# A change to a kernel

A Trainium2 kernel in raw Bass. Each change is traced through the code before it is run; then its result is given, and at the end why.

## The inputs

The reference program's inputs, by name, type and shape:

~~~text
L0_attn_a_x: float32 [8, 512, 128]
L0_attn_a_Wqkv: float32 [3072, 128]
L0_attn_a_bqkv: float32 [3072]
L0_attn_a_Wout: float32 [128, 1024]
L0_attn_a_bout: float32 [128]
L0_attn_a_rel_k_emb: float32 [129, 64]
L0_attn_a_rel_v_emb: float32 [129, 64]
L0_attn_a_alphas_raw: float32 [3, 16]
L0_attn_b_W_in: float32 [296, 128]
L0_attn_b_conv_w: float32 [160, 1, 4]
L0_attn_b_conv_b: float32 [160]
L0_attn_b_dt_bias: float32 [8]
L0_attn_b_A_log: float32 [8]
L0_attn_b_Dskip: float32 [8]
L0_attn_b_ln_w: float32 [256]
L0_attn_b_ln_b: float32 [256]
L0_attn_b_W_out: float32 [128, 256]
L0_ffn_wg: float32 [128, 8]
L0_ffn_W: float32 [8, 128, 128]
L0_ffn_b: float32 [8, 128]
~~~

## The kernel

This version passes the check below. Parts that the changes do not touch are left out, as marked.

~~~python
from contextlib import ExitStack
import concourse.bass as bass
import concourse.mybir as mybir
from concourse.alu_op_type import AluOpType as ALU
F32 = mybir.dt.float32
ACT = mybir.ActivationFunctionType
AX = mybir.AxisListType
P = 128
B, N, D = 8, 512, 128
NT = N // P
TILES = B * NT
EPS = 1e-5
H, DH, ORDER = 16, 64, 3
# ... lines 14 to 29 left out
class Namespace:
    pass
# ... lines 32 to 34 left out
def bcast(ap, dims):
    return bass.AP(ap.tensor, ap.offset, [list(ap.ap[0])] + [list(d) for d in dims])
def two_at_a_time(eng, count, body, with_half=False):
    for k in range(2):
        body(k, k, True, *([0] if with_half else []))
    with eng.Fori(1, count // 2) as g:
# ... lines 41 to 126 stand in the diff
        sem(f"{tag}_{n}") for n in ("stats", "merged", "vareps", "rstd", "scaled", "turned", "kept", "products"))
    return s
def group_buffers(sb):
    w = Namespace()
    w.stats = sb("group_stats", [P, GROUPS, 4, 6])
    w.mv = sb("group_mean_var", [P, GROUPS, 4, 2])
    w.vareps = sb("group_vareps", [P, GROUPS, 4])
    w.rstd = sb("group_rstd", [P, GROUPS, 4])
    w.mhalf = sb("group_mhalf", [P, 4])
    w.xn = sb("group_xn", [P, 2, 4 * D])
    return w
def group_stats(nc, dve, s, w, X, i):
    for c in range(4):
        last = nc.vector.bn_stats(w.stats[:, i, c, :], X[:, (i * 4 + c) * D:(i * 4 + c + 1) * D])
    last.then_inc(s.stats, 1)
    dve.wait_ge(s.stats, i + 1)
    for c in range(4):
        last = nc.vector.bn_aggr(w.mv[:, i, c, :], w.stats[:, i, c, :])
    last.then_inc(s.merged, 1)
    dve.wait_ge(s.merged, i + 1)
    nc.vector.tensor_scalar(w.vareps[:, i, :], w.mv[:, i, :, 1], EPS, None, ALU.add).then_inc(s.vareps, 1)
def group_rstd(nc, pool, s, w, i):
    pool.wait_ge(s.vareps, i + 1)
    nc.gpsimd.tensor_tensor(w.rstd[:, i, :], w.vareps[:, i, :], w.mhalf[:, :], ALU.pow).then_inc(s.rstd, 1)
def group_scale(nc, dve, s, w, X, i, xn):
    dve.wait_ge(s.rstd, i + 1)
    for c in range(4):
        last = nc.vector.tensor_scalar(xn[:, c * D:(c + 1) * D], X[:, (i * 4 + c) * D:(i * 4 + c + 1) * D],
                                       w.mv[:, i, c, 0:1], w.rstd[:, i, c:c + 1], ALU.subtract, ALU.mult)
    last.then_inc(s.scaled, 1)
def group_turn(nc, pe, s, i, xn, bank, ident, banks=2):
    pe.wait_ge(s.scaled, i + 1)
    if i >= banks:
        pe.wait_ge(s.kept, i + 1 - banks)
    for c in range(4):
        last = nc.tensor.transpose(bank[:, c * P:(c + 1) * P], xn[:, c * D:(c + 1) * D], ident[:, :])
    last.then_inc(s.turned, 1)
def group_keep(nc, act, s, i, bank, XNT):
    act.wait_ge(s.turned, i + 1)
    nc.scalar.activation(XNT[:, i * 4 * P:(i + 1) * 4 * P], bank[:, :], ACT.Copy).then_inc(s.kept, 1)
def group_products(nc, pe, s, i, W, XNT, bank):
    pe.wait_ge(s.kept, i + 1)
    for t in range(4 * i, 4 * i + 4):
        last = nc.tensor.matmul(bank[:, t * 8:(t + 1) * 8], XNT[:, t * P:(t + 1) * P], W, start=True, stop=True)
    last.then_inc(s.products, 1)
def set_up(nc, sem, sb, ps, a, k, t, wr, r, gs, gw, x_in):
    q_in, o_in, w_in, cleared, consts, turned, kept, chain, masks = (
        sem(f"setup_{n}") for n in ("q_in", "o_in", "w_in", "cleared", "consts", "turned", "kept", "chain", "masks"))
# ... lines 175 to 190 left out
    with nc.Block() as block:
        @block.sync
        def _(sp):
# ... lines 194 to 210 left out
            sp.dma_start(k.bout[:, :], a["bout"].rearrange("(o n) -> o n", o=1)
                         .to_broadcast([P, D])).then_inc(w_in, 16)
# ... lines 213 to 215 left out
            for q in range(2):
                rows = bass.AP(t.p_dram[q], P + RECT, [[2 * PITCH, P], [PITCH, 2], [1, P]])
                sp.dma_start(rows, zeros[:, 0:2 * P].rearrange("p (h c) -> p h c", h=2)).then_inc(cleared, 16)
                sp.dma_start(bass.AP(t.p_dram[q], 0, [[P, 1], [1, P]]), zeros[0:1, 0:P]).then_inc(cleared, 16)
# ... lines 220 to 224 left out
        def _(pool):
            nc.gpsimd.memset(zeros[:, :], 0.0).then_inc(consts, 1)
            nc.gpsimd.memset(k.ident[:, :], 0.0)
            nc.gpsimd.memset(anti[:, :], 0.0).then_inc(consts, 1)
            pool.wait_ge(consts, 2)
            nc.gpsimd.affine_select(out=k.ident[:, :], in_=k.ident[:, :], compare_op=ALU.not_equal, fill=1.0,
                                    base=0, pattern=[[-1, P]], channel_multiplier=1)
            nc.gpsimd.affine_select(out=anti[:, :], in_=anti[:, :], compare_op=ALU.not_equal, fill=1.0,
                                    base=-(P - 1), pattern=[[1, P]], channel_multiplier=1).then_inc(consts, 1)
            group_rstd(nc, pool, gs, gw, 0)
            pool.wait_ge(masks, 1)
            for m, base in ((r.before, 0), (r.upto, 1)):
                nc.gpsimd.affine_select(out=m[:, :], in_=m[:, :], compare_op=ALU.is_gt, fill=0.0,
                                        base=base, pattern=[[1, P]], channel_multiplier=-1)
            nc.gpsimd.affine_select(out=r.after[:, :], in_=r.after[:, :], compare_op=ALU.is_gt, fill=0.0,
                                    base=0, pattern=[[-1, P]], channel_multiplier=1)
        @block.scalar
        def _(act):
            act.dma_start(wqkv[:, :, :], a["Wqkv"].rearrange("(c p) d -> p c d", p=P)).then_inc(q_in, 16)
            act.dma_start(wout[:, :], a["Wout"]).then_inc(o_in, 16)
            group_keep(nc, act, gs, 0, ps[7], k.XNT)
            act.wait_ge(w_in, 16 * LOADS)
            nc.scalar.activation(al1[:, :], al[:, :], ACT.Exp, scale=-1.0).then_inc(chain, 1)
            for g in range(8):
                act.wait_ge(turned, g + 1)
                which, half = divmod(g, 2)
                if which < 3:
                    to = t.TJ[:, 4 * half:4 * half + 4, which * P:(which + 1) * P]
                else:
                    to = t.TO[:, 4 * half:4 * half + 4, 0:P]
                nc.scalar.activation(to, ps[g % 4][:, :].rearrange("p (c n) -> p c n", c=4), ACT.Copy).then_inc(kept, 1)
        @block.tensor
        def _(pe):
            pe.wait_ge(consts, 3)
            group_turn(nc, pe, gs, 0, gw.xn[:, 0, :], ps[7], k.ident)
            pe.wait_ge(q_in, 16)
            for g in range(8):
                if g >= 4:
                    pe.wait_ge(kept, g - 3)
                if g == 6:
                    pe.wait_ge(o_in, 16)
                for c in range(4):
                    src = wqkv[:, g * 4 + c, :] if g < 6 else wout[:, ((g - 6) * 4 + c) * P:((g - 6) * 4 + c + 1) * P]
                    last = nc.tensor.transpose(ps[g % 4][:, c * P:(c + 1) * P], src, k.ident[:, :])
                last.then_inc(turned, 1)
            pe.wait_ge(w_in, 16 * LOADS)
            nc.tensor.transpose(ps[4][:, 0:3 * PAIRS], bqkv[:, :], k.ident[0:3 * PAIRS, 0:3 * PAIRS])
            nc.tensor.transpose(ps[5][:, 0:P], relk[:, :], anti[:, :])
            nc.tensor.matmul(ps[6][:, 0:DH], anti[:, :], relv[:, :], start=True, stop=True).then_inc(turned, 1)
        @block.vector
        def _(dve):
# ... lines 276 to 319 left out
class Slots:
# ... lines 321 to 326 left out
    def back(self, slots):
# ... lines 328 to 354 left out
def attention(nc, sem, sb, ps, k, t, first, x_in, gs, gw, wr, r, loaded, load):
    s = Namespace()
    rest_turned, rest_kept, rest_exp = (sem(f"rest_{n}") for n in ("turned", "kept", "exp"))
# ... lines 358 to 390 left out
    s.out_added = sem("att_out_added")
# ... lines 392 to 438 left out
    with nc.Block() as block:
        @block.sync
        def _(sp):
            def body(z, par):
# ... lines 443 to 492 left out
        def _(pe):
            def body(z, par):
                T = z.T
                old, av, prev = z.iteration(-3), z.iteration(-2), z.iteration(-1)
                cur, nxt = z.iteration(0), z.iteration(1)
# ... lines 498 to 551 left out
                if m and m[1] < 3:
                    it, step, mpar, _ = m
# ... lines 554 to 631 left out
                if m and m[1] < 3:
                    it, step, mpar, _ = m
# ... lines 634 to 663 left out
        def _(act):
            def body(z, par):
# ... lines 666 to 668 left out
                if m:
                    it, step, mpar, pair = m
                    act.wait_ge(s.mixed, it * ORDER + step)
                    summed, turned = {1: (it * 5 - 3, it * 2), 2: (it * 5 - 1, it * 2 + 1),
# ... lines 673 to 714 left out
                if m and m[1] < 3:
                    it, step, mpar, _ = m
# ... lines 717 to 801 left out
        def _(dve):
# ... lines 803 to 811 left out
            def body(z, par):
# ... lines 813 to 843 left out
                for rnd in range(4):
                    for h in range(2):
                        kept, shortened = known(dve, 2 * n + h + 1, 6 * n + (rnd - 1) * 2 + h + 1)
# ... lines 847 to 873 left out
        def _(pool):
# ... lines 875 to 882 left out
            def body(z, par):
                m = mixing(z, par)
                if m:
                    it, step, mpar, pair = m
                    alpha = t.TO[:, pair, O_AL + step - 1:O_AL + step]
                    made, before = known(pool, it * ORDER + step, it * 5 + 2 * step - 3)
# ... lines 889 to 893 left out
                    else:
                        pool.wait_ge(s.res_chain, before)
                    nc.gpsimd.tensor_scalar((res if step == 1 else tmp)[:, :],
                                            mixed[(mpar + step - 1) % 2][:, :], alpha, 1.0,
                                            ALU.mult, ALU.mult).then_inc(s.res_chain, 1)
                    if step > 1:
                        pool.wait_ge(s.res_chain, it * 5 + 2 * step - 2)
                        nc.gpsimd.tensor_tensor(res[:, :], res[:, :], tmp[:, :], ALU.add).then_inc(s.res_chain, 1)
                if z.T == 2 and (old := z.iteration(-3)) is not None:
                    pool.wait_ge(s.out_kept, old + 1)
                    if not early(old):
                        pool.wait_ge(s.out_added, old)
                    Xb = k.X[:, tokens(old)]
                    nc.gpsimd.tensor_tensor(Xb, outs[:, :], Xb, ALU.add).then_inc(s.out_added, 1)
                if c := z.back(3):
                    it, Tc, n = c
                    q = Tc % 2
                    found, used, before = known(pool, 6 * n + 6, 2 * n - 2, 2 * n)
# ... lines 912 to 918 left out
                    nc.gpsimd.tensor_scalar(neg[q][:, :, :], ends, -1.0, 0.0, ALU.mult, ALU.add).then_inc(s.negated, 1)
                    pool.wait_ge(s.negated, turned_over)
                    if not early(before):
                        pool.wait_ge(s.masked, before)
                    for h in range(2):
                        nc.gpsimd.tensor_scalar(cut[:, h, :], sc[Tc][:, h, :], neg[q][:, h, 1:2], STEEP,
                                                ALU.add, ALU.mult).then_inc(s.compared, 1)
# ... lines 926 to 929 left out
                    for h in range(2):
                        pool.wait_ge(s.cut, 2 * n + h + 1)
                        nc.gpsimd.tensor_tensor(sc[Tc][:, h, :], sc[Tc][:, h, :], cut[:, h, :],
                                                ALU.add).then_inc(s.masked, 1)
# ... lines 934 to 936 left out
                if y := z.back(4):
# ... lines 938 to 940 left out
                    for h in range(2):
                        row = t.prob[Ty][:, h, HALF:HALF + N]
                        nc.gpsimd.tensor_scalar(row, row, inv[Ty][:, h:h + 1], 1.0,
                                                ALU.mult, ALU.mult).then_inc(s.probs, 1)
# ... lines 945 to 948 left out
E, CAP = 8, TILES * P // 8
HALF_IN = 128
MH, MP, MS = 8, 16, 16
# ... lines 952 to 963 left out
def load_rest(nc, sp, loaded, a, w, r, part):
# ... lines 965 to 982 left out
    elif part == 3:
        sp.dma_start(w.out[:, :], a["b_W_out"]).then_inc(loaded, 16)
        sp.dma_start(r.wg[:, :], a["f_wg"]).then_inc(loaded, 16)
# ... lines 986 to 993 left out
    elif part == 6:
        sp.dma_start(r.cbb[SECOND:SECOND + MS, :], cb[P + MS:P + 2 * MS, :]).then_inc(loaded, 16)
        everywhere(r.dtb[:, :], a["b_dt_bias"])
        everywhere(w.alog[:, :], a["b_A_log"])
    elif part == 7:
        everywhere(r.dskip[:, :], a["b_Dskip"])
# ... lines 1000 to 1027 stand in the diff
    b.score = sb(f"{tag}_score", [P, n8])
    b.mask = sb(f"{tag}_mask", [P, n8])
    b.loc = sb(f"{tag}_loc", [P, n8])
    b.keep = sb(f"{tag}_keep", [P, n8])
    b.gate8 = sb(f"{tag}_gate8", [P, n8])
    b.prev = sb(f"{tag}_prev", [P, n8])
# ... lines 1034 to 1044 left out
    def v3(x):
        return x[:, :].rearrange("p (t e) -> p t e", e=E)
    def over(x):
        return bcast(x[:, :], [[1, TILES], [0, E]])
# ... lines 1049 to 1056 stand in the diff
        @block.scalar
        def _(act):
            act.wait_ge(ex_done, 1)
            nc.scalar.activation(b.exp[:, :], b.diff[:, :], ACT.Exp).then_inc(ex_done, 1)
        @block.vector
        def _(dve):
            chain = [0]
            def link(ins):
# ... lines 1065 to 1076 stand in the diff
            link(nc.vector.tensor_tensor(v3(b.score), v3(b.same), bcast(r.rank[:, :], [[0, TILES], [1, E]]), ALU.mult))
            link(nc.vector.tensor_reduce(out=b.best[:, :], in_=v3(b.score), axis=AX.X, op=ALU.max))
            nc.vector.tensor_tensor(v3(b.mask), v3(b.score), over(b.best), ALU.is_equal).then_inc(step, 1)
            dve.wait_ge(ex_done, 2)
            link(nc.vector.tensor_reduce(out=b.total[:, :], in_=v3(b.exp), axis=AX.X, op=ALU.add))
# ... lines 1082 to 1095 left out
    with nc.Block() as block:
        if out is not None:
            @block.sync
            def _(sp):
                for i in range(GROUPS):
                    sp.wait_ge(stream_added, i + 1)
                    sp.dma_start(out[i, :, :].rearrange("(t p) d -> p t d", p=P),
                                 k.X[:, i * 512:(i + 1) * 512].rearrange("p (t d) -> p t d", d=D)).then_inc(out_stored, 16)
                sp.wait_ge(out_stored, 16 * GROUPS)
        @block.tensor
        def _(pe):
# ... lines 1107 to 1141 left out
        def _(act):
            for i in range(GROUPS):
# ... lines 1144 to 1147 left out
                nc.scalar.activation(gt[par][:, :], GT[0:E, :], ACT.Copy).then_inc(g_kept, 1)
# ... lines 1149 to 1165 left out
        def _(dve):
            def stats(i):
                dve.wait_ge(stream_added, i + 1)
                group_stats(nc, dve, follow, gw, k.X, i)
            def scale(i):
                if i >= 2:
                    dve.wait_ge(follow.turned, i - 1)
                group_scale(nc, dve, follow, gw, k.X, i, gw.xn[:, i % 2, :])
            for i in range(GROUPS):
                par = i % 2
                for c in range(4):
# ... lines 1177 to 1188 left out
                    if c == 0:
                        X4 = k.X[:, i * 512:(i + 1) * 512]
                        dve.wait_ge(bias_made, i + 1)
                        nc.vector.tensor_tensor(X4, BIAS[:, :], X4, ALU.add).then_inc(bias_added, 1)
# ... lines 1193 to 1200 left out
        def _(pool):
            for i in range(GROUPS):
                par = i % 2
                four = sums[par][:, :, :].rearrange("p t (e f) -> p t e f", e=4)
                pool.wait_ge(summed, i * 4 + 4)
                if i:
                    pool.wait_ge(stream_added, i)
                nc.gpsimd.tensor_tensor(two_sums[:, :, :, :], four[:, :, 0:2, :], four[:, :, 2:4, :],
                                        ALU.add).then_inc(tree, 1)
                pool.wait_ge(tree, i * 2 + 1)
                nc.gpsimd.tensor_tensor(one_sum[:, :, :], two_sums[:, :, 0, :], two_sums[:, :, 1, :],
                                        ALU.add).then_inc(tree, 1)
                pool.wait_ge(tree, i * 2 + 2)
                pool.wait_ge(bias_added, i + 1)
                X4 = k.X[:, i * 512:(i + 1) * 512].rearrange("p (t f) -> p t f", t=4)
# ... lines 1216 to 1222 stand in the diff
    step, e_done, sums, dt_chain = S("step"), S("exp"), S("sums"), S("dt_chain")
    n8 = TILES * MH
    b = Namespace()
    b.raw = sb("mixer_raw", [P, n8])
    b.v = sb("mixer_v", [P, n8])
    b.neg = sb("mixer_neg", [P, n8])
# ... lines 1229 to 1235 left out
    with nc.Block() as block:
        @block.tensor
        def _(pe):
            pe.wait_ge(step, 2)
            nc.tensor.matmul(ps[4][:, 0:n8], r.after[:, :], b.a[:, :], start=True, stop=True)
            nc.tensor.matmul(ps[5][:, 0:n8], r.upto[:, :], b.a[:, :], start=True, stop=True)
            nc.tensor.matmul(ps[6][:, 0:n8], r.ones[:, :], b.a[:, :], start=True, stop=True).then_inc(sums, 1)
        @block.scalar
        def _(act):
            act.wait_ge(step, 1)
            nc.scalar.activation(b.e[:, :], b.neg[:, :], ACT.Exp).then_inc(e_done, 1)
            act.wait_ge(e_done, 1)
            nc.scalar.activation(b.log[:, :], b.e[:, :], ACT.Ln, bias=1.0).then_inc(e_done, 1)
            act.wait_ge(sums, 1)
            for bank, to in ((ps[4], b.to_end), (ps[5], b.from_start), (ps[6], b.whole)):
                nc.scalar.activation(to[:, :], bank[:, 0:n8], ACT.Exp).then_inc(e_done, 1)
        @block.vector
        def _(dve):
            dve.wait_ge(made.products, GROUPS)
            nc.vector.tensor_copy(b.raw[:, :], ps[7][:, 0:n8]).then_inc(raw_kept, 1)
            dve.wait_ge(raw_kept, 1)
            v3, raw3 = (x[:, :].rearrange("p (t e) -> p t e", e=MH) for x in (b.v, b.raw))
            nc.vector.tensor_tensor(v3, raw3, bcast(r.dtb[:, :], [[0, TILES], [1, MH]]), ALU.add).then_inc(dt_chain, 1)
            dve.wait_ge(dt_chain, 1)
            nc.vector.scalar_tensor_tensor(out=b.neg[:, :], in0=b.v[:, :], scalar=-1.0, in1=b.v[:, :],
                                           op0=ALU.mult, op1=ALU.min).then_inc(step, 1)
            dve.wait_ge(e_done, 2)
            nc.vector.scalar_tensor_tensor(out=b.dt[:, :], in0=b.v[:, :], scalar=0.0, in1=b.log[:, :],
                                           op0=ALU.max, op1=ALU.add).then_inc(dt_chain, 1)
            dve.wait_ge(dt_chain, 2)
            nc.vector.tensor_tensor(b.a[:, :].rearrange("p (t e) -> p t e", e=MH),
                                    b.dt[:, :].rearrange("p (t e) -> p t e", e=MH),
                                    bcast(r.A[:, :], [[0, TILES], [1, MH]]), ALU.mult).then_inc(step, 1)
# ... lines 1269 to 1271 left out
    m.conv_in = S("conv_in")
# ... lines 1273 to 1275 left out
    m.turned = S("turned")
    m.turned_used = S("turned_used")
# ... lines 1278 to 1284 left out
    m.var = S("var")
    m.rstd = S("rstd")
    m.scaled = S("scaled")
    m.yn_turned = S("yn_turned")
    m.yt_kept = S("yt_kept")
    m.out_made = S("out_made")
# ... lines 1291 to 1296 stand in the diff
    bp = sb("mixer_conv_bc", [2 * SECOND, PAD + N])
    cx = [sb(f"mixer_sum_x{q}", [P, N]) for q in range(2)]
    cb = [sb(f"mixer_sum_bc{q}", [2 * SECOND, N]) for q in range(2)]
    tx, hx = sb("mixer_tanh_x", [P, N]), sb("mixer_half_x", [P, N])
# ... lines 1301 to 1314 left out
    st, st2 = sb("mixer_state", [MS, MH, MP]), sb("mixer_state_decayed", [MS, MH, MP])
# ... lines 1316 to 1318 left out
    w.mean2 = sb("mixer_n_mean2", [P, NT])
    w.mean = sb("mixer_n_mean", [P, NT])
    w.diff = sb("mixer_n_diff", [P, NT])
    w.diff2 = sb("mixer_n_diff2", [P, NT])
    w.var2 = sb("mixer_n_var2", [P, NT])
    w.var = sb("mixer_n_var", [P, NT])
    w.vareps = sb("mixer_n_vareps", [P, NT])
    w.rstd = sb("mixer_n_rstd", [P, NT])
    w.mhalf = sb("mixer_n_mhalf", [P, NT])
    T1, DF, Y, O = ps[3], ps[4:6], ps[6], ps[7]
    PX, PB, PZ = ps[0], ps[1], ps[2]
    CONV_LINKS, CHUNK_LINKS = 2 * (CONV - 1), 4 * NT + 3
# ... lines 1331 to 1342 stand in the diff
            return i + 1, i, i - 1
        return tuple(x if 0 <= x < B else None for x in (i + 1, i, i - 1))
    with nc.Block() as block:
        @block.sync
        def _(sp):
            def body(i, par, first):
                at, used = known(sp, i * N, (i - 1) * 3)
                if not first:
                    sp.wait_ge(m.projected, used)
                sp.dma_start(xs[par][:, :], k.XNT[:, bass.ds(at, N)]).then_inc(xs_in[par], 16)
            two_at_a_time(sp, B, body)
        @block.tensor
        def _(pe):
            def first_half(j, par, c):
# ... lines 1357 to 1359 left out
                    pe.wait_ge(m.exps, t)
                for h in range(MH):
                    last = nc.tensor.matmul(DF[h // 4][:, (h % 4) * P:(h % 4 + 1) * P], al[q][:, h, :], r.upto[:, :],
                                            start=True, stop=True)
# ... lines 1364 to 1369 stand in the diff
                nc.tensor.transpose(T1[:, P:P + MS], bs[par][:, cols], k.ident[0:MS, 0:MS])
                nc.tensor.matmul(T1[:, 2 * P:3 * P], bs[par][:, cols], cs[par][:, cols],
                                 start=True, stop=True).then_inc(m.turned, 1)
            def second_half(j, par, c):
                t, q, cols = j * NT + c, c % 2, slice(c * P, (c + 1) * P)
# ... lines 1375 to 1379 left out
                nc.tensor.matmul(Y[:, P:2 * P], cs[par][:, cols], st[:, :, :].rearrange("n h p -> n (h p)"),
                                 start=True, stop=True)
                nc.tensor.matmul(Y[0:MS, 2 * P:3 * P], bt[q][:, :], xd[q][:, :, :].rearrange("s h p -> s (h p)"),
                                 start=True, stop=True).then_inc(m.y_made, 1)
            def projections(j, par, pairs):
# ... lines 1385 to 1390 stand in the diff
                                 start=True, stop=True).then_inc(m.projected, 1)
                for c in range(NT):
                    last = nc.tensor.matmul(PZ[:, c * P:(c + 1) * P], xs[par][:, c * P:(c + 1) * P], r.win[:, 0:P],
                                            start=True, stop=True)
                last.then_inc(m.projected, 1)
            def turn_normed(j, c):
                t = j * NT + c
                pe.wait_ge(m.scaled, t + 1)
                if not early(t):
                    pe.wait_ge(m.out_added, t)
# ... lines 1401 to 1408 left out
                last.then_inc(m.out_made, 1)
            def body(i, par, pairs):
                front, cur, back = stages(i)
# ... lines 1412 to 1417 stand in the diff
                    if cur is not None:
                        second_half(cur, par, c)
                    if back is not None:
                        turn_normed(back, c)
                    if cur is not None and c + 2 < NT:
# ... lines 1423 to 1428 stand in the diff
            def decays(j, c):
                t, q = j * NT + c, c % 2
                act.wait_ge(m.diffs, t + 1)
# ... lines 1432 to 1437 left out
            def projected(j, par):
# ... lines 1439 to 1441 left out
                nc.scalar.activation(xp[:, PAD:], PX[:, :], ACT.Copy).then_inc(m.conv_in, 1)
                act.wait_ge(m.projected, j * 3 + 2)
                nc.scalar.activation(bp[:, PAD:], PB[0:2 * SECOND, :], ACT.Copy).then_inc(m.conv_in, 1)
                act.wait_ge(m.projected, j * 3 + 3)
                if not early(j - 1):
                    act.wait_ge(m.scaled, (j - 1) * NT)
                nc.scalar.activation(yz[par][:, :, HALF_IN:], PZ[:, :].rearrange("p (c e) -> p c e", c=NT),
                                     ACT.Copy).then_inc(m.conv_in, 1)
            def squash(j):
                for of, to, half, bias, n in ((cx, tx, hx, r.cbx2, 1), (cb, tb, hb, r.cbb2, 2)):
# ... lines 1452 to 1455 left out
                    nc.scalar.activation(half[:, :], of[1][:, :], ACT.Identity, bias=bias[:, :],
                                         scale=0.5).then_inc(m.squashed, 1)
            def keep_turned(j, c):
# ... lines 1459 to 1462 left out
                for e in range(2):
                    last = nc.scalar.activation(yt[:, e, :], O[:, e * P:(e + 1) * P], ACT.Identity,
                                                scale=r.lnw[:, e:e + 1], bias=r.lnb[:, e:e + 1])
                last.then_inc(m.yt_kept, 1)
            def body(i, par, pairs):
                front, cur, back = stages(i)
# ... lines 1469 to 1474 stand in the diff
                    if back is not None:
                        keep_turned(back, c)
                    if cur is not None:
                        decays(cur, c + 2)
                if front is not None:
                    squash(front)
# ... lines 1481 to 1486 stand in the diff
            def spread(j, c):
                t, q = j * NT + c, c % 2
                if not early(t - 1):
                    pool.wait_ge(m.diffs, t - 1)
                nc.gpsimd.tensor_tensor(al[q][:, :, :], bcast(r.after[:, :], [[0, MH], [1, P]]),
                                        b.a[:, bass.ds(t * MH, MH)].unsqueeze(2).to_broadcast([P, MH, P]),
                                        ALU.mult).then_inc(m.spread, 1)
            def body(i, par, pairs):
                front, cur, back = stages(i)
                if cur is not None:
                    spread(cur, 2)
                    spread(cur, 3)
                if front is not None:
                    spread(front, 0)
                    spread(front, 1)
# ... lines 1502 to 1507 stand in the diff
            nc.vector.memset(w.mhalf[:, :], -0.5)
            nc.vector.memset(xp[:, 0:PAD], 0.0)
            nc.vector.memset(bp[:, 0:PAD], 0.0).then_inc(m.padded, 1)
            dve.wait_ge(m.padded, 1)
            def convolution(j):
                at = {}
                count = 0
                for tap in range(CONV):
                    for which, src, acc, weight in (("x", xp, cx, r.cwx), ("bc", bp, cb, r.cwb)):
                        if tap == 0:
                            dve.wait_ge(m.conv_in, j * 3 + (1 if which == "x" else 2))
                            done = nc.vector.tensor_scalar(acc[0][:, :], src[:, 0:N], weight[:, 0:1], None, ALU.mult)
                        else:
                            dve.wait_ge(m.conv_link, j * CONV_LINKS + at[which])
                            done = nc.vector.scalar_tensor_tensor(
                                out=acc[tap % 2][:, :], in0=src[:, tap:tap + N], scalar=weight[:, tap:tap + 1],
                                in1=acc[1 - tap % 2][:, :], op0=ALU.mult, op1=ALU.add)
                        if tap < CONV - 1:
                            count += 1
                            at[which] = count
                            done.then_inc(m.conv_link, 1)
                        else:
                            done.then_inc(m.conv_out, 1)
            def silu(j, par):
                dve.wait_ge(m.squashed, j * 2 + 1)
                nc.vector.scalar_tensor_tensor(out=xc[par][:, :], in0=tx[:, :], scalar=1.0, in1=hx[:, :],
                                               op0=ALU.add, op1=ALU.mult).then_inc(m.silu, 1)
                dve.wait_ge(m.squashed, j * 2 + 2)
                nc.vector.scalar_tensor_tensor(out=bs[par][:, :], in0=tb[0:MS, :], scalar=1.0, in1=hb[0:MS, :],
                                               op0=ALU.add, op1=ALU.mult).then_inc(m.silu, 1)
                nc.vector.scalar_tensor_tensor(out=cs[par][:, :], in0=tb[SECOND:SECOND + MS, :], scalar=1.0,
                                               in1=hb[SECOND:SECOND + MS, :],
                                               op0=ALU.add, op1=ALU.mult).then_inc(m.silu, 1)
            def body(i, par, pairs):
                front, cur, back = stages(i)
# ... lines 1543 to 1547 left out
                def before(c):
                    t, q = cur * NT + c, c % 2
                    dve.wait_ge(m.turned, t + 1)
# ... lines 1551 to 1554 left out
                    nc.vector.tensor_tensor(yz[par][:, c, 0:HALF_IN].rearrange("p (h w) -> p h w", h=MH), xrows,
                                            r.dskip[:, :].unsqueeze(2).to_broadcast([P, MH, MP]),
                                            ALU.mult).then_inc(m.turned_used, 1)
# ... lines 1558 to 1564 left out
                def behind(c):
# ... lines 1566 to 1575 left out
                    nc.vector.tensor_tensor(st[:, :, :], Y[0:MS, 2 * P:3 * P].rearrange("n (h w) -> n h w", h=MH),
                                            st2[:, :, :], ALU.add).then_inc(m.y_used, 1)
# ... lines 1578 to 1580 left out
                def into_stream(c):
# ... lines 1582 to 1584 left out
                    nc.vector.tensor_tensor(Xc, O[:, 2 * P:3 * P], Xc, ALU.add).then_inc(m.out_added, 1)
# ... lines 1586 to 1598 left out
                if cur is not None:
                    dve.wait_ge(m.link, n)
                    dve.wait_ge(m.conv_in, cur * 3 + 3)
# ... lines 1602 to 1611 left out
                    n = link(nc.vector.tensor_scalar(w.var[:, :], w.var2[:, :], 0.5 / HALF_IN, EPS, ALU.mult, ALU.add))
                    dve.wait_ge(m.link, n)
                    nc.vector.scalar_tensor_tensor(out=w.vareps[:, :], in0=w.diff2[:, :], scalar=0.25, in1=w.var[:, :],
                                                   op0=ALU.mult, op1=ALU.add).then_inc(m.var, 1)
                    if links[0] != CHUNK_LINKS:
# ... lines 1617 to 1622 stand in the diff
                    dve.wait_ge(m.rstd, cur + 1)
                    if not early(cur):
                        dve.wait_ge(m.yn_turned, cur * NT)
# ... lines 1626 to 1654 stand in the diff
            return outer.enter_context(nc.semaphore(name))
        def allocate(ctx):
            return lambda name, shape: ctx.enter_context(nc.sbuf_tensor(name, shape, F32))
        ps = [outer.enter_context(nc.psum_tensor(f"bank{q}", [P, 512], F32)) for q in range(8)]
        k = Namespace()
        keep = allocate(outer)
        k.X = keep("stream", [P, TILES * D])
        k.XNT = keep("stream_normed_t", [P, TILES * P])
# ... lines 1663 to 1670 stand in the diff
        r.cwx = keep("rest_cwx", [P, CONV])
        r.cwb = keep("rest_cwb", [2 * SECOND, CONV])
        r.cbx = keep("rest_cbx", [P, 1])
        r.cbb = keep("rest_cbb", [2 * SECOND, 1])
        r.dtb = keep("rest_dtb", [P, MH])
# ... lines 1676 to 1679 left out
        r.before = keep("rest_before", [P, P])
        r.upto = keep("rest_upto", [P, P])
        r.after = keep("rest_after", [P, P])
# ... lines 1683 to 1688 left out
        r.cbb2 = keep("rest_cbb2", [2 * SECOND, 1])
        r.A = keep("rest_A", [P, MH])
        r.alog_e = keep("a_log_exp", [P, MH])
        wr = rest_rows(keep)
        gw = group_buffers(keep)
# ... lines 1694 to 1699 stand in the diff
            load_rest(nc, sp, rest_loaded, a, wr, r, part)
        with ExitStack() as ctx:
            sb = allocate(ctx)
            t = Namespace()
# ... lines 1704 to 1714 left out
            with ExitStack() as ctx2:
                set_up(nc, sem, allocate(ctx2), ps, a, k, t, wr, r, norm1, gw, x_in)
            attention(nc, sem, sb, ps, k, t, norm1, x_in, norm2, gw, wr, r, rest_loaded, load)
        with ExitStack() as ctx:
# ... lines 1719 to 1728 stand in the diff
    from concourse import mybir as _mybir
    from concourse.bass_utils import run_bass_kernel_spmd as _run
    nc = _bacc.Bacc("TRN2", target_bir_lowering=False, num_devices=1)
# ... lines 1732 to 1741 left out
~~~

## The check

Each version is built for the chip and then run in the instruction-level simulator with its race detector on. The run must end, and the outputs must be finite and agree with the reference within bounds. A version can fail by a data race, a semaphore race, a deadlock, NaN or inf, wrong values, a read of memory that it has not written, or a refusal by the build. The simulator fills memory that was never written with NaN and refuses most reads of bytes that still belong to an earlier tile.

## Change 1, to the kernel above

~~~diff
--- before.py
+++ after.py
@@ -41,86 +41,6 @@
         for k in range(2):
             body(g * 2 + k, k, False, *([g] if with_half else []))
 GROUPS = TILES // 4
-def norm_sems(sem, tag):
-    s = Namespace()
-    s.before = 0
-    s.stats, s.chain, s.var, s.rstd = (sem(f"{tag}_{n}") for n in ("stats", "chain", "var", "rstd"))
-    s.scaled, s.transposed, s.stored = (sem(f"{tag}_{n}") for n in ("scaled", "transposed", "stored"))
-    return s
-def norm_buffers(sb, tag):
-    w = Namespace()
-    w.stats = sb(f"{tag}_stats", [P, TILES * 6])
-    w.mean2 = sb(f"{tag}_mean2", [P, TILES])
-    w.diff = sb(f"{tag}_diff", [P, TILES])
-    w.diff2 = sb(f"{tag}_diff2", [P, TILES])
-    w.var2 = sb(f"{tag}_var2", [P, TILES])
-    w.mean = sb(f"{tag}_mean", [P, TILES])
-    w.var = sb(f"{tag}_var", [P, TILES])
-    w.vareps = sb(f"{tag}_vareps", [P, TILES])
-    w.rstd = sb(f"{tag}_rstd", [P, TILES])
-    w.mhalf = sb(f"{tag}_mhalf", [P, TILES])
-    w.xn = sb(f"{tag}_xn", [P, 2, 4 * D])
-    return w
-NORM_PARTS = 2
-PART = TILES // NORM_PARTS
-def norm_vector(nc, dve, s, w, X):
-    nc.vector.memset(w.mhalf[:, :], -0.5)
-    st = w.stats[:, :].rearrange("p (t s) -> p t s", s=6)
-    steps = PART // 8
-    for part in range(NORM_PARTS):
-        r = slice(part * PART, (part + 1) * PART)
-        with dve.Fori(part * steps, (part + 1) * steps) as g:
-            for k in range(8):
-                last = nc.vector.bn_stats(w.stats[:, bass.ds(g * 48 + k * 6, 6)], X[:, bass.ds((g * 8 + k) * D, D)])
-            last.then_inc(s.stats, 1)
-        dve.wait_ge(s.stats, s.before * NORM_PARTS * steps + (part + 1) * steps)
-        nc.vector.tensor_tensor(w.mean2[:, r], st[:, r, 1], st[:, r, 4], ALU.add)
-        nc.vector.tensor_tensor(w.diff[:, r], st[:, r, 1], st[:, r, 4], ALU.subtract)
-        nc.vector.tensor_tensor(w.var2[:, r], st[:, r, 2], st[:, r, 5], ALU.add).then_inc(s.chain, 1)
-        dve.wait_ge(s.chain, 2 * (s.before * NORM_PARTS + part) + 1)
-        nc.vector.tensor_tensor(w.diff2[:, r], w.diff[:, r], w.diff[:, r], ALU.mult)
-        nc.vector.tensor_scalar(w.mean[:, r], w.mean2[:, r], 0.5, None, ALU.mult)
-        nc.vector.tensor_scalar(w.var[:, r], w.var2[:, r], 1.0 / D, EPS, ALU.mult, ALU.add).then_inc(s.chain, 1)
-        dve.wait_ge(s.chain, 2 * (s.before * NORM_PARTS + part) + 2)
-        nc.vector.scalar_tensor_tensor(out=w.vareps[:, r], in0=w.diff2[:, r], scalar=0.25, in1=w.var[:, r],
-                                       op0=ALU.mult, op1=ALU.add).then_inc(s.var, 1)
-    def scale(i, par, first):
-        if not first:
-            dve.wait_ge(s.transposed, s.before * GROUPS + i - 1)
-        for k in range(4):
-            last = nc.vector.tensor_scalar(w.xn[:, par, k * D:(k + 1) * D],
-                                           X[:, bass.ds((i * 4 + k) * D, D)],
-                                           w.mean[:, bass.ds(i * 4 + k, 1)], w.rstd[:, bass.ds(i * 4 + k, 1)],
-                                           ALU.subtract, ALU.mult)
-        last.then_inc(s.scaled, 1)
-    of_part = PART // 4
-    dve.wait_ge(s.rstd, s.before * NORM_PARTS + 1)
-    for i in range(of_part):
-        scale(i, i % 2, i < 2)
-    dve.wait_ge(s.rstd, (s.before + 1) * NORM_PARTS)
-    with dve.Fori(of_part // 2, GROUPS // 2) as g:
-        for k in range(2):
-            scale(g * 2 + k, k, False)
-def norm_gpsimd(nc, pool, s, w):
-    for part in range(NORM_PARTS):
-        r = slice(part * PART, (part + 1) * PART)
-        pool.wait_ge(s.var, s.before * NORM_PARTS + part + 1)
-        nc.gpsimd.tensor_tensor(w.rstd[:, r], w.vareps[:, r], w.mhalf[:, r], ALU.pow).then_inc(s.rstd, 1)
-def norm_tensor(nc, pe, s, w, banks, ident):
-    def transpose(i, par, first):
-        pe.wait_ge(s.scaled, s.before * GROUPS + i + 1)
-        if not first:
-            pe.wait_ge(s.stored, s.before * GROUPS + i - 1)
-        for k in range(4):
-            last = nc.tensor.transpose(banks[par][:, k * P:(k + 1) * P], w.xn[:, par, k * D:(k + 1) * D],
-                                       ident[:, :])
-        last.then_inc(s.transposed, 1)
-    two_at_a_time(pe, GROUPS, transpose)
-def norm_scalar(nc, act, s, banks, XNT):
-    def store(i, par, first):
-        act.wait_ge(s.transposed, s.before * GROUPS + i + 1)
-        nc.scalar.activation(XNT[:, bass.ds(i * 4 * P, 4 * P)], banks[par][:, :], ACT.Copy).then_inc(s.stored, 1)
-    two_at_a_time(act, GROUPS, store)
 def group_sems(sem, tag):
     s = Namespace()
     s.stats, s.merged, s.vareps, s.rstd, s.scaled, s.turned, s.kept, s.products = (
@@ -1000,28 +920,17 @@
         with few(reason="256 values each, once"):
             sp.dma_start(r.lnw[:, :], a["b_ln_w"].rearrange("(c p) -> p c", p=P)).then_inc(loaded, 16)
             sp.dma_start(r.lnb[:, :], a["b_ln_b"].rearrange("(c p) -> p c", p=P)).then_inc(loaded, 16)
-def eight_sems(sem, tag):
-    s = Namespace()
-    s.made, s.stored = (sem(f"{tag}_{n}") for n in ("made", "stored"))
-    return s
-def eight_tensor(nc, pe, s, W, XNT, bank):
-    for t in range(TILES):
-        last = nc.tensor.matmul(bank[:, t * 8:(t + 1) * 8], XNT[:, t * P:(t + 1) * P], W, start=True, stop=True)
-    last.then_inc(s.made, 1)
-def eight_vector(nc, dve, s, OUT, bank):
-    dve.wait_ge(s.made, 1)
-    nc.vector.tensor_copy(OUT[:, :], bank[:, 0:TILES * 8]).then_inc(s.stored, 1)
-def experts(nc, sem, sb, ps, k, r, tag, made=None, follow=None, gw=None, out=None):
+def experts(nc, sem, sb, ps, k, r, tag, made=None, follow=None, gw=None, out=None, logits=None):
     def S(n):
         return sem(f"{tag}_{n}")
-    g = eight_sems(sem, f"{tag}_logits")
+    logit_kept = S("logit_kept")
     step, ex_done, counted, gates = S("step"), S("exp"), S("counted"), S("gates")
     g_turned, g_kept, bias_made, bias_added = (S(n) for n in ("g_turned", "g_kept", "bias_made", "bias_added"))
     near_made, far_made, far_scaled, out_stored = (S(n) for n in ("near_made", "far_made", "far_scaled", "out_stored"))
     summed, tree, stream_added = (S(n) for n in ("summed", "tree", "stream_added"))
     n8 = TILES * E
     b = Namespace()
-    b.logit = sb(f"{tag}_logit", [P, n8])
+    b.logit = sb(f"{tag}_logit", [P, n8]) if logits is None else logits
     b.diff = sb(f"{tag}_diff", [P, n8])
     b.exp = sb(f"{tag}_exp", [P, n8])
     b.same = sb(f"{tag}_same", [P, n8])
@@ -1049,8 +958,6 @@
     with nc.Block() as block:
         @block.tensor
         def _(pe):
-            if made is None:
-                eight_tensor(nc, pe, g, r.wg[:, :], k.XNT, ps[3])
             pe.wait_ge(step, 1)
             nc.tensor.matmul(ps[4][:, 0:n8], r.before[:, :], b.mask[:, :], start=True, stop=True)
             nc.tensor.matmul(ps[5][:, 0:n8], r.ones[:, :], b.mask[:, :], start=True, stop=True).then_inc(counted, 1)
@@ -1065,12 +972,10 @@
                 chain[0] += 1
                 ins.then_inc(gates, 1)
                 dve.wait_ge(gates, chain[0])
-            if made is None:
-                dve.wait_ge(g.made, 1)
-            else:
+            if logits is None:
                 dve.wait_ge(made.products, GROUPS)
-            nc.vector.tensor_copy(b.logit[:, :], ps[3][:, 0:n8]).then_inc(g.stored, 1)
-            dve.wait_ge(g.stored, 1)
+                nc.vector.tensor_copy(b.logit[:, :], ps[3][:, 0:n8]).then_inc(logit_kept, 1)
+                dve.wait_ge(logit_kept, 1)
             link(nc.vector.tensor_reduce(out=b.top[:, :], in_=v3(b.logit), axis=AX.X, op=ALU.max))
             nc.vector.tensor_tensor(v3(b.diff), v3(b.logit), over(b.top), ALU.subtract).then_inc(ex_done, 1)
             link(nc.vector.tensor_tensor(v3(b.same), v3(b.logit), over(b.top), ALU.is_equal))
@@ -1216,7 +1121,7 @@
                 nc.gpsimd.tensor_tensor(X4, one_sum[:, :, :], X4, ALU.add).then_inc(stream_added, 1)
                 if follow:
                     group_rstd(nc, pool, follow, gw, i)
-def mixer(nc, sem, sb, ps, k, r, made):
+def mixer(nc, sem, sb, ps, k, r, made, follow, gw):
     def S(n):
         return sem(f"mixer_{n}")
     raw_kept = S("raw_kept")
@@ -1291,6 +1196,7 @@
     m.out_added = S("out_added")
     m.link = S("link")
     m.conv_link = S("conv_link")
+    m.logits_kept = S("logits_kept")
     xs = [sb(f"mixer_xs{q}", [P, N]) for q in range(2)]
     PAD = CONV - 1
     xp = sb("mixer_conv_x", [P, PAD + N])
@@ -1331,12 +1237,7 @@
     def heads(x, t):
         return x[:, bass.ds(t * MH, MH)].unsqueeze(2).to_broadcast([P, MH, MP])
     def run_steps(eng, body):
-        for i in range(-1, 3):
-            body(i, i % 2, (i + 1) // 2)
-        with eng.Fori(1, B // 2 - 1) as g:
-            body(g * 2 + 1, 1, g + 1)
-            body(g * 2 + 2, 0, g + 1)
-        for i in range(B - 1, B + 1):
+        for i in range(-1, B + 2):
             body(i, i % 2, (i + 1) // 2)
     def stages(i):
         if not isinstance(i, int):
@@ -1364,6 +1265,8 @@
                 last.then_inc(m.diffs, 1)
                 if c == 0:
                     pe.wait_ge(m.silu, j * 3 + 3)
+                    if j >= 3:
+                        pe.wait_ge(m.logits_kept, j - 2)
                 if not early(t):
                     pe.wait_ge(m.turned_used, t)
                 nc.tensor.transpose(T1[:, 0:P], xc[par][:, cols], k.ident[:, :])
@@ -1385,6 +1288,8 @@
                 pe.wait_ge(xs_in[par], (pairs + 1) * 16)
                 if not early(j):
                     pe.wait_ge(m.conv_in, j * 3)
+                if j >= 3:
+                    pe.wait_ge(follow.kept, j - 2)
                 nc.tensor.matmul(PX[:, :], r.win[:, P:2 * P], xs[par][:, :],
                                  start=True, stop=True).then_inc(m.projected, 1)
                 nc.tensor.matmul(PB[0:2 * SECOND, :], r.win[:, 2 * P:2 * P + 2 * SECOND], xs[par][:, :],
@@ -1412,6 +1317,10 @@
                 if cur is not None:
                     first_half(cur, par, 0)
                     first_half(cur, par, 1)
+                if (done := i - 2) >= 0:
+                    if cur is not None:
+                        pe.wait_ge(m.conv_in, cur * 3 + 1)
+                    group_turn(nc, pe, follow, done, gw.xn[:, done % 2, :], PX, k.ident, 1)
                 if front is not None:
                     projections(front, 1 - par, pairs)
                 for c in range(NT):
@@ -1423,6 +1332,15 @@
                         first_half(cur, par, c + 2)
                     if back is not None:
                         output(back, c)
+                if done >= 0:
+                    pe.wait_ge(follow.kept, done + 1)
+                    if cur is not None:
+                        pe.wait_ge(m.turned_used, (cur + 1) * NT)
+                    for c in range(NT):
+                        t = done * NT + c
+                        last = nc.tensor.matmul(T1[:, 3 * P + c * E:3 * P + (c + 1) * E], k.XNT[:, t * P:(t + 1) * P],
+                                                follow.W, start=True, stop=True)
+                    last.then_inc(follow.products, 1)
             run_steps(pe, body)
         @block.scalar
         def _(act):
@@ -1469,6 +1387,8 @@
                 if cur is not None:
                     decays(cur, 0)
                     decays(cur, 1)
+                if (done := i - 2) >= 0:
+                    group_keep(nc, act, follow, done, PX, k.XNT)
                 if front is not None:
                     projected(front, 1 - par)
                 for c in range(2):
@@ -1481,6 +1401,10 @@
                 for c in range(2, NT):
                     if back is not None:
                         keep_turned(back, c)
+                if done >= 0:
+                    act.wait_ge(follow.products, done + 1)
+                    nc.scalar.activation(follow.logits[:, done * NT * E:(done + 1) * NT * E],
+                                         T1[:, 3 * P:3 * P + NT * E], ACT.Copy).then_inc(m.logits_kept, 1)
             run_steps(act, body)
         @block.gpsimd
         def _(pool):
@@ -1502,6 +1426,8 @@
                 if cur is not None:
                     pool.wait_ge(m.var, cur + 1)
                     nc.gpsimd.tensor_tensor(w.rstd[:, :], w.vareps[:, :], w.mhalf[:, :], ALU.pow).then_inc(m.rstd, 1)
+                if back is not None:
+                    group_rstd(nc, pool, follow, gw, back)
             run_steps(pool, body)
         @block.vector
         def _(dve):
@@ -1617,6 +1543,8 @@
                         raise ValueError(f"CHUNK_LINKS is {links[0]}")
                 if back is not None:
                     into_stream(NT - 1)
+                    dve.wait_ge(m.out_added, (back + 1) * NT)
+                    group_stats(nc, dve, follow, gw, k.X, back)
                 if front is not None:
                     silu(front, 1 - par)
                 if cur is not None:
@@ -1626,29 +1554,16 @@
                     for c in range(NT):
                         nc.vector.tensor_scalar(yn[:, c, :], yz[par][:, c, :], w.mean[:, c:c + 1], w.rstd[:, c:c + 1],
                                                 ALU.subtract, ALU.mult).then_inc(m.scaled, 1)
+                if back is not None:
+                    if back >= 2:
+                        dve.wait_ge(follow.turned, back - 1)
+                    group_scale(nc, dve, follow, gw, k.X, back, gw.xn[:, back % 2, :])
             run_steps(dve, body)
 INPUTS = ("L0_attn_a_x", "L0_attn_a_Wqkv", "L0_attn_a_bqkv", "L0_attn_a_Wout", "L0_attn_a_bout",
           "L0_attn_a_rel_k_emb", "L0_attn_a_rel_v_emb", "L0_attn_a_alphas_raw", "L0_attn_b_W_in",
           "L0_attn_b_conv_w", "L0_attn_b_conv_b", "L0_attn_b_dt_bias", "L0_attn_b_A_log",
           "L0_attn_b_Dskip", "L0_attn_b_ln_w", "L0_attn_b_ln_b", "L0_attn_b_W_out", "L0_ffn_wg",
           "L0_ffn_W", "L0_ffn_b")
-def norm(nc, s, ps, k, w, load=None):
-    with nc.Block() as block:
-        if load:
-            block.sync(load)
-        @block.vector
-        def _(dve):
-            norm_vector(nc, dve, s, w, k.X)
-        @block.gpsimd
-        def _(pool):
-            norm_gpsimd(nc, pool, s, w)
-        @block.tensor
-        def _(pe):
-            norm_tensor(nc, pe, s, w, ps[0:2], k.ident)
-        @block.scalar
-        def _(act):
-            norm_scalar(nc, act, s, ps[0:2], k.XNT)
-    s.before += 1
 def program(nc, a, out):
     with ExitStack() as outer:
         def sem(name):
@@ -1663,8 +1578,6 @@
         k.ident = keep("identity", [P, P])
         k.bout = keep("attention_out_bias", [P, D])
         k.zeros = keep("zeros", [P, 2 * P])
-        w = norm_buffers(keep, "norm")
-        norms = norm_sems(sem, "norm")
         r = Namespace()
         r.wg = keep("rest_wg", [P, E])
         r.eb = keep("rest_eb", [E, D])
@@ -1694,6 +1607,8 @@
         norm1 = group_sems(sem, "norm1")
         norm2 = group_sems(sem, "norm2")
         norm3 = group_sems(sem, "norm3")
+        norm4 = group_sems(sem, "norm4")
+        k.logits = keep("last_logits", [P, TILES * E])
         x_in = [sem(f"x_in{q}") for q in range(4)]
         rest_loaded = sem("rest_loaded")
         def load(sp, part):
@@ -1719,10 +1634,11 @@
             norm3.W = r.wdt[:, :]
             experts(nc, sem, allocate(ctx), ps, k, r, "experts1", norm2, norm3, gw)
         with ExitStack() as ctx:
-            mixer(nc, sem, allocate(ctx), ps, k, r, norm3)
-        norm(nc, norms, ps, k, w)
+            norm4.W = r.wg[:, :]
+            norm4.logits = k.logits
+            mixer(nc, sem, allocate(ctx), ps, k, r, norm3, norm4, gw)
         with ExitStack() as ctx:
-            experts(nc, sem, allocate(ctx), ps, k, r, "experts2", out=out)
+            experts(nc, sem, allocate(ctx), ps, k, r, "experts2", out=out, logits=k.logits)
 def kernel(**inputs):
     import numpy as _np
     import concourse.bacc as _bacc
~~~

### Trace

1. The diff, in order.
 - Removes `norm_sems`, `norm_buffers`, `norm_vector`, `norm_gpsimd`, `norm_tensor`, `norm_scalar`: buffers `norm_*`, banks 0 and 1, 7 semaphores.
 - Removes `eight_*`. `experts` gets `logits=None`, semaphore `logit_kept`, and an optional `b.logit`; the PE matmul into `ps[3]` goes.
 - `mixer` gets `follow, gw` and the semaphore `logits_kept`.
 - `run_steps` is unrolled over `range(-1, B + 2)`.
 - PE: new waits in `first_half` and `projections`; `group_turn` into `PX` (`ps[0]`); logit matmuls into `T1` (`ps[3]`) columns 384..415.
 - ACT: `group_keep` from `PX` into `k.XNT`; copy of `T1` into `follow.logits`.
 - Pool: `group_rstd`. DVE: `group_stats`, `group_scale`.
 - `program`: `norm` gone, `norm4` and `k.logits` [P, 256] added, calls changed.

2. Step range. `range(-1, 10)` gives i = -1..9. `stages(9)` is (10, 9, 8), all None. `stages(8)` gives back = 7. `done = i - 2` runs 0..7 for i = 2..9, which is GROUPS = 8 groups of 4 tiles. Does unrolling change the input waits? For i = -1, `pairs` = 0, front 0 in parity 0, wait 16. For i = 1, `pairs` = 1, front 2, parity 0, wait 32. For i = 6, `pairs` = 3, front 7, parity 1, wait 64, and DMAs 1, 3, 5, 7 give 64. Integer i at 7 and 8 already took these paths. At i = 9 all printed work outside `done` is guarded by None tests; part of the DVE body is left out.

3. `PX`. Writers: `projections(j)` at step j-1, `group_turn(done)` at step done+2. Readers: the `xp` copy and `group_keep`, both ACT.
 - Step 2: `group_turn(0)` waits `conv_in` >= 2*3+1 = 7, the `xp` copy of sequence 2, then `scaled` >= 1. Then `projections(3)` waits `follow.kept` >= 1.
 - Step 5: `conv_in` >= 16, group 3 turned, with `kept` >= 3 from `banks` = 1; `projections(6)` waits `kept` >= 4.
 - Step 7: `conv_in` >= 22, the last projection's `xp` copy. Steps 8 and 9 have no cur, but no projection has written PX since; `kept` >= 6 and >= 7 guard it.
 Every reuse of the bank is closed by one of these waits.

4. `T1` columns 384..415. The other uses are 0:128, 128:144 and 256:384, so bytes do not overlap, and 416 <= 512. Could the bank itself be shared in time? At step 2, PE waits `turned_used` >= 12 before the logit matmuls, that is, all four chunks of sequence 2 consumed. Some DVE reads of `T1` stand in lines left out, but `first_half` rewrites the same columns for chunk t behind `turned_used` >= t, so this count is what releases the tile's bytes.
 ACT's read: `products` >= done+1. The next PE write is `first_half(3, .., 0)` at step 3, behind `logits_kept` >= 1, exactly the copy of group 0; at step 7, j = 7 waits 5, groups 0..4. DVE reads `T1` only after `m.turned`, which follows that wait, so the ACT and DVE reads do not meet either.

5. Steps 8 and 9 have no `first_half`, so no direct `logits_kept` wait. Can the group 6 matmuls at step 8 overtake ACT's read of group 5? PE waits `follow.kept` >= 7. That increment comes from `group_keep(6)`, issued on ACT after the group 5 copy. The Trainium skill's PSUM page calls the ScalarE queue strict FIFO, and the increment fires on completion. This is an order by ACT's in-order execution, not a direct wait. Moreover the chain `group_keep(6)` to `kept` is later than the whole earlier ACT read. Step 9 has the same shape with `kept` >= 8. It closes on the ScalarE FIFO.

6. Accumulation bits: all matmuls in `T1` carry `start=True, stop=True`, and nothing accumulates across instructions there. Clearing bits keeps data, as the Trainium skill's PSUM page states, so neighbouring columns keep their values.

7. `k.XNT` is both the mixer's input and the new output. Does `group_keep(done)` overwrite columns that a DMA still reads? The DMA of sequence d raises `xs_in`, PE waits for it in `projections(d)` at step d-1, and `group_turn(d)` follows on PE at step d+2; ACT waits `turned` >= d+1. Group 0 at step 2: DMA 0 awaited at step -1. Group 7 at step 9: DMA 7 awaited at step 6. Width 4*P = 512 = N, so group d covers only sequence d. Ordered.

8. `gw` on DVE. `group_stats(back)` waits `out_added` >= (back+1)*4, after `into_stream(NT - 1)`, so stream writes have landed. `stats`, `merged` and `vareps` count one per group; back runs 0..7 in order. Pool `group_rstd` waits `vareps` >= back+1; `gw.mhalf` outlives the set-up and served the earlier norms, its write being in lines left out. `group_scale` waits `rstd` >= back+1. Reuse of `xn`: back = 2 at step 3 waits `turned` >= 1, group 0, parity 0; back = 7 waits 6, group 5, parity 1. Correct slots.

9. Is there a cycle? At step i, PE's `group_turn(i-2)` needs DVE's `group_scale(i-2)`, at the end of DVE step i-1. That needs `m.rstd` for i-1, `follow.rstd` from Pool step i-1, and `follow.turned` >= i-3, from PE step i-2 at the latest. Nothing from PE step i.
 ACT step i: `group_keep` stands before `projected(front)`, and waits on PE after `first_half(cur, 0)` and `(cur, 1)`; those need ACT's `decays(cur, 0)`, issued earlier, and DVE's chunk 0 release. `conv_in` for the front already stood behind these two PE calls, so DVE must already serve chunk 0 before its convolution waits.
 PE's end: `kept` from early in ACT step i; `turned_used` >= (cur+1)*4 from DVE chunk 3, whose input PE issued at c = 1. ACT's end waits `products` after all `keep_turned` and `squash`. Pool's `group_rstd` waits on `into_stream(3)`, whose PE work needs spreads 2 and 3 of cur, issued at the start of Pool's step. No cycle.

10. Logits. Group d writes `logits[:, 32d:32d+32]`; 8 groups fill 256 columns, matching the layout t*8. `r.wg` is what the removed matmul also used, and part 3 loads it during attention; experts1 runs in between. `experts2` gets `k.logits`, written under that name by ACT in the preceding block. `b.logit` for `experts1` still copies from `ps[3]` after `made.products`. Both steps of the `experts` chain use `gates` and `ex_done`, untouched.

11. Legality and resources. Pool touches only SBUF (`vareps`, `mhalf`, `rstd`); ACT and DVE write fp32. The fp32 transposes have 128x128 operands, as in `norm1`. Semaphores: 7 + 4 removed, 8 + 1 + 2 added, net zero. SBUF falls: 768 + 9*128 + 4096 = 6016 bytes removed, 1024 added. No printed line still names `w`, `norms` or `g` of the removed code.

12. The numbers: norm4 uses bn_stats/bn_aggr with EPS and power -0.5, the same formula as the norms feeding attention and the mixer, after the full mixer addition. XNT for group 7 is kept at step 9, before the block ends.

13. Weighing. No fault appears. The riskiest access is the logit matmul into the shared bank `T1`; it closes by `pe.wait_ge(m.turned_used, (cur + 1) * NT)` on one side and `pe.wait_ge(m.logits_kept, j - 2)` on the other, with ACT's order behind `follow.kept` in the last two steps. The residue is in the left-out DVE lines. The forecast is a pass.

Verdict before the run: it passes the check (chance of passing: 87 in 100).

### Result

The version passed the check. It also gave the right result on a Trainium2 chip.

## Why change 1 passed

A near version failed with a data race:

~~~text
PsumBankConflict: PSUM bank conflict (core 0): PE WRITE(bank3) and the earlier Activation READ(bank3) both use PSUM bank 3, partitions 0-31, and nothing orders them: the earlier instruction is Activation instruction #4590 and engine PE is only synchronized with Activation instructions through #4586.
Prior Instruction I-42255 : ACT Activation wait:S[norm4_products]>=1 out=[dt.float32@last_logits_set:[[256, 128], [1, 32]]] in=[dt.float32@bank3_set+384:[[512, 128], [1, 32]], 0, 1, 0] func=ActivationFunctionType.Copy  update:S[mixer_logits_kept]++1
[cut]
~~~

From that version to this one:

~~~diff
--- before.py
+++ after.py
@@ -1266,4 +1266,6 @@
                 if c == 0:
                     pe.wait_ge(m.silu, j * 3 + 3)
+                    if j >= 3:
+                        pe.wait_ge(m.logits_kept, j - 2)
                 if not early(t):
                     pe.wait_ge(m.turned_used, t)
@@ -1322,15 +1324,4 @@
                 if front is not None:
                     projections(front, 1 - par, pairs)
-                if done >= 0:
-                    pe.wait_ge(follow.kept, done + 1)
-                    if cur is not None:
-                        pe.wait_ge(m.turned_used, cur * NT + 2)
-                    if done:
-                        pe.wait_ge(m.logits_kept, done)
-                    for c in range(NT):
-                        t = done * NT + c
-                        last = nc.tensor.matmul(T1[:, 3 * P + c * E:3 * P + (c + 1) * E], k.XNT[:, t * P:(t + 1) * P],
-                                                follow.W, start=True, stop=True)
-                    last.then_inc(follow.products, 1)
                 for c in range(NT):
                     if cur is not None:
@@ -1342,4 +1333,13 @@
                     if back is not None:
                         output(back, c)
+                if done >= 0:
+                    pe.wait_ge(follow.kept, done + 1)
+                    if cur is not None:
+                        pe.wait_ge(m.turned_used, (cur + 1) * NT)
+                    for c in range(NT):
+                        t = done * NT + c
+                        last = nc.tensor.matmul(T1[:, 3 * P + c * E:3 * P + (c + 1) * E], k.XNT[:, t * P:(t + 1) * P],
+                                                follow.W, start=True, stop=True)
+                    last.then_inc(follow.products, 1)
             run_steps(pe, body)
         @block.scalar
@@ -1392,8 +1392,4 @@
                 if front is not None:
                     projected(front, 1 - par)
-                if done >= 0:
-                    act.wait_ge(follow.products, done + 1)
-                    nc.scalar.activation(follow.logits[:, done * NT * E:(done + 1) * NT * E],
-                                         T1[:, 3 * P:3 * P + NT * E], ACT.Copy).then_inc(m.logits_kept, 1)
                 for c in range(2):
                     if back is not None:
@@ -1406,4 +1402,8 @@
                     if back is not None:
                         keep_turned(back, c)
+                if done >= 0:
+                    act.wait_ge(follow.products, done + 1)
+                    nc.scalar.activation(follow.logits[:, done * NT * E:(done + 1) * NT * E],
+                                         T1[:, 3 * P:3 * P + NT * E], ACT.Copy).then_inc(m.logits_kept, 1)
             run_steps(act, body)
         @block.gpsimd
~~~

The place most easily broken is bank 3, `T1 = ps[3]`: PE writes it for each chunk, DVE reads it, and ACT now reads columns 384 to 415. The columns are disjoint, but the PSUM skill page forbids two engines on one bank and quadrant at once, and the message applies that rule.

In the near version the logit matmuls and ACT's copy stood before the chunk loop. `logits_kept` was awaited only before the next logit matmuls. The named read waits `norm4_products` >= 1, so it is group 0's copy, in step 2. The PE write is cut from the message. Likely it is in `first_half(cur, par, c + 2)` of that step, at c = 0, which waited for no logit copy. "Through #4586" fits `group_keep` with the three `projected` copies between it and #4590.

Here the matmuls come after the loop, behind `pe.wait_ge(m.turned_used, (cur + 1) * NT)`: 12 at step 2, so DVE has released all four chunks. The next PE write to the bank is `first_half(3, .., 0)`, behind `pe.wait_ge(m.logits_kept, j - 2)`, which is 1, group 0's copy. At j = 7 it is 5, groups 0 to 4. Steps 8 and 9 have no `first_half`; `follow.kept` >= 7 and >= 8 follows the previous copy in ACT's queue.

The trace in hindsight. The forecast was right. Step 4 decided it, with both sides of the bank's hand-over; step 5 covered the last two steps. Recounted: 12 and 5 in step 4, 7, 16 and 22 in step 3, 6016 bytes against 1024, and 11 semaphores against 11. Step 5 rests on ACT's queue order and reads completion order into it; the page says strict FIFO, and the detector accepted the order. Left-out lines carry part of steps 2, 4, 8 and 10: the DVE body at step 9, the DVE reads of `T1`, the fill of `gw.mhalf`, and when part 3 loads `r.wg`. The passing run settles these for the checker, and the correct chip run agrees with it.

To carry over. When a small result is placed in spare columns of a PSUM bank that other engines already use, check that every later PE write to that bank, not only to those columns, waits for the new reader, and that the old reader has finished before the new one starts.
